# A change to a kernel

A Trainium2 kernel in raw Bass. Each change is traced through the code before it is run; then its result is given, and at the end why.

## The inputs

From the reference program:

~~~python
kernel_name = 'mk_adj_resnorm_d2_adj_r2_4db42d'
_drawn_inputs = setup_inputs
def setup_inputs(seed: int=0):
    np.random.seed(seed)
    _w = jnp.asarray
    def _rec_inputs():
        import jax
        import jax.numpy as jnp
        _gk = jax.random.key(seed)
        x = -0.0002928 + 1 * jax.random.normal(jax.random.fold_in(_gk, 1), (4096, 256), jnp.float32)
        _w = (1.0 + jnp.arange(4096, dtype=jnp.float32)) ** (-0.5)
        _w = _w / _w.mean()
        _pij = jnp.clip(0.00195312 * _w[:, None] * _w[None, :], 0.0, 1.0)
        _a = jax.random.uniform(jax.random.fold_in(_gk, 2), (4096, 4096)) < _pij
        adj = _a.astype(jnp.int32)
        return (x, adj)
    x, adj = _rec_inputs()
    def _L0_gnn_setup():
        import jax, jax.numpy as jnp
        import numpy as np
        EPS = 1e-08
        key = jax.random.key(seed)
        k1, k2, k3 = jax.random.split(key, 3)
        N, IN_DIM, OUT_DIM = (4096, 256, 256)
        h = jax.random.normal(k1, (N, IN_DIM), dtype=jnp.float32)
        adj = jax.random.randint(k2, (N, N), 0, 2, dtype=jnp.int32)
        W = jax.random.normal(k3, (OUT_DIM, IN_DIM), dtype=jnp.float32) * (1.0 / np.sqrt(IN_DIM))
        return {'h': h, 'adj': adj, 'W': W}
    _L0_gnn_all = _L0_gnn_setup()
    _L0_gnn_in = {k: v for k, v in _L0_gnn_all.items() if k in ('W',)}
    del _L0_gnn_all
    def _L1_gnn_setup():
        import jax, jax.numpy as jnp
        import numpy as np
        N, D_IN, D_OUT = (4096, 256, 256)
        key = jax.random.key(seed)
        ks = jax.random.split(key, 8)
        scale_in = 1.0 / np.sqrt(D_IN)
        scale_cat = 1.0 / np.sqrt(2 * D_OUT)
        return {'x': jax.random.normal(ks[0], (N, D_IN), dtype=jnp.float32), 'adj': jax.random.randint(ks[1], (N, N), 0, 2, dtype=jnp.int32), 'W_self': jax.random.uniform(ks[2], (D_IN, D_OUT), jnp.float32, -scale_in, scale_in), 'b_self': jax.random.uniform(ks[3], (D_OUT,), jnp.float32, -scale_in, scale_in), 'W_nb': jax.random.uniform(ks[4], (D_IN, D_OUT), jnp.float32, -scale_in, scale_in), 'b_nb': jax.random.uniform(ks[5], (D_OUT,), jnp.float32, -scale_in, scale_in), 'W_comb': jax.random.uniform(ks[6], (2 * D_OUT, D_OUT), jnp.float32, -scale_cat, scale_cat), 'b_comb': jax.random.uniform(ks[7], (D_OUT,), jnp.float32, -scale_cat, scale_cat)}
    _L1_gnn_all = _L1_gnn_setup()
    _L1_gnn_in = {k: v for k, v in _L1_gnn_all.items() if k in ('W_self', 'b_self', 'W_nb', 'b_nb', 'W_comb', 'b_comb')}
    del _L1_gnn_all
    return {'x': x, 'adj': adj, 'L0_gnn_W': _L0_gnn_in['W'], 'L1_gnn_W_self': _L1_gnn_in['W_self'], 'L1_gnn_b_self': _L1_gnn_in['b_self'], 'L1_gnn_W_nb': _L1_gnn_in['W_nb'], 'L1_gnn_b_nb': _L1_gnn_in['b_nb'], 'L1_gnn_W_comb': _L1_gnn_in['W_comb'], 'L1_gnn_b_comb': _L1_gnn_in['b_comb']}
def setup_inputs(seed=0):
    import zlib
    import numpy as np
    out = dict(_drawn_inputs(seed))
    spreads = {}
    factors = {'L1_gnn_b_self': 6.225, 'L1_gnn_b_nb': 5.271, 'L1_gnn_b_comb': 3.169}
    for name, (base, spread) in spreads.items():
        noise = np.random.default_rng([zlib.crc32(name.encode()), seed]).standard_normal(out[name].shape)
        drawn = base * np.exp(spread * noise) if base else spread * noise
        out[name] = jnp.asarray(drawn.astype(out[name].dtype))
    for name, factor in factors.items():
        out[name] = (out[name] * factor).astype(out[name].dtype)
    return out
~~~

## The kernel

This version passes the check below. Parts that the changes do not touch are left out, as marked.

~~~python
from contextlib import ExitStack
import concourse.bass as bass
from concourse import mybir
F32, F16, F8, I32, U8 = (mybir.dt.float32, mybir.dt.float16, mybir.dt.float8e4, mybir.dt.int32,
                          mybir.dt.uint8)
ALU = mybir.AluOpType
ACT = mybir.ActivationFunctionType
AX = mybir.AxisListType
P = 128
N, D = 4096, 256
KD = D // P
NB = N // P
# ... lines 13 to 24 stand in the diff
LN_EPS = 1e-5
UNIT_SCALE = 4096.0
PROB_SCALE = 4096.0
FEAT_RANGE = 16384.0
NORM_SCALE = 2048.0
EPS_MATTERS_BELOW = 0.5
def wait(engine, semaphore, value):
    if not (isinstance(value, int) and value <= 0):
        engine.wait_ge(semaphore, value)
def wait_apart(engine, semaphore, value, passed):
    wait(engine, semaphore, value)
    if not isinstance(value, int):
        engine.sem_inc(passed, 1)
def tiles_before(a):
    pairs = sum(G - 1 - k for k in range(a))
    return GB * a + STEP_TILES * pairs, GB * (a + pairs), (GB * a + STEP_TILES * pairs) // 2
class Steps:
    def __init__(self, engine, semaphore, base):
        self.engine, self.semaphore, self.base, self.count = engine, semaphore, base, 0
    def step(self, instruction):
        instruction.then_inc(self.semaphore, 1)
        self.count += 1
        return self.base + self.count
    def join(self, value):
        self.engine.wait_ge(self.semaphore, value)
def gnn_program(nc, xT, x, adjT, w0T, w_selfT, b_self, w_nbT, b_nb, w_comb, b_comb, out):
    mask_spill = nc.dram_tensor("mask_spill", [G, P, NB, GW], U8, kind="Internal").ap()
# ... lines 52 to 59 left out
    with ctx:
        def sb(name, shape, dt):
            return ctx.enter_context(nc.sbuf_tensor(name, shape, dt))
        def sem(name):
            return ctx.enter_context(nc.semaphore(name))
        big = sb("big", [P, G, GB * (AUG + D) // 2], F32)
        big16 = big[:, :, :].bitcast(F16)
        def wh_of(g):
            return big[:, g, 0:GB * D].rearrange("p (b d) -> p b d", d=D)
# ... lines 69 to 80 left out
        unit = work[:, 4 * GW:8 * GW].bitcast(F16).rearrange("p (r h b d) -> p r h b d", r=2, h=2, b=GB)
# ... lines 82 to 87 left out
        mgroup = sb("mgroup", [P, 2, NB * GW], F8)
        setup_w = mgroup[:, 0, :].bitcast(F32)
        w_selfT_sb = setup_w[:, 0:KD * D].rearrange("p (k n) -> p k n", k=KD)
        w_nbT_sb = setup_w[:, KD * D:2 * KD * D].rearrange("p (k n) -> p k n", k=KD)
        w_comb_sb = setup_w[:, 2 * KD * D:4 * KD * D].rearrange("p (k n) -> p k n", k=2 * KD)
        norm_bc = mgroup[:, 1, :].bitcast(F32)
        w0T_sb = sb("w0T_sb", [P, KD, D], F32)
        mixw = sb("mixw", [P, 2 * KD, D], F32)
        bias_col = sb("bias_col", [P, 2 * KD], F32)
        agg_rows = sb("agg_rows", [P, 2 * D], F32)
        agg = agg_rows[:, :].rearrange("p (r d) -> p r d", r=2)
        bias_wide = agg_rows[:, :].rearrange("p (k m) -> p k m", k=2 * KD)
        bias_comb = sb("bias_comb", [1, D], F32)
        bias_bc = sb("bias_bc", [P, D], F32)
        ident = sb("ident", [P, P], F32)
        ident16 = sb("ident16", [P, P], F16)
        ones = sb("ones", [P, P], F32)
# ... lines 105 to 109 left out
        nsq = sb("nsq", [P, NB], F32)
        nsq_safe = sb("nsq_safe", [P, NB], F32)
        unit_mul = sb("unit_mul", [P, NB], F32)
        rnorm = sb("rnorm", [P, NB], F32)
        norm = sb("norm", [P, NB], F32)
        norm_row = sb("norm_row", [NB, P], F32)
        adj_diag = sb("adj_diag", [P, NB], I32)
        diag_a = sb("diag_a", [P, NB], F32)
        diag_b = sb("diag_b", [P, NB], F32)
        diag_e = sb("diag_e", [P, NB], F32)
        diag_w = sb("diag_w", [P, NB], F32)
# ... lines 121 to 124 left out
        extremes = sb("extremes", [P, 2], F32)
        scale_row = sb("scale_row", [1, 4], F32)
        scales = sb("scales", [P, 2], F32)
        eps_flag = sb("eps_flag", [1, 1], I32)
# ... lines 129 to 136 left out
        ps = ctx.enter_context(nc.psum_tensor("ps", [P, 8, GW], F32))
        def wh_ps(slot, b):
            return ps[:, 2 * slot + b // 2, (b % 2) * D:(b % 2 + 1) * D]
        def unitT_ps(slot, half):
            return ps[:, 4 + 2 * half + slot, :].bitcast(F16).rearrange("p (k i) -> p k i", k=KD)
        def score_ps(tile):
            return ps[:, tile % 2, :]
        def turned_ps(u, width):
            return ps[:, 2 + u, 0:width]
# ... lines 146 to 156 stand in the diff
        xT_loaded = [sem(f"xT_loaded{i}") for i in range(4)]
        setup_loaded = sem("setup_loaded")
        diag_loaded = sem("diag_loaded")
        consts_cleared = sem("consts_cleared")
        consts_ready = sem("consts_ready")
        ones_ready = sem("ones_ready")
        wh_done = sem("wh_done")
        nsq_ready = sem("nsq_ready")
# ... lines 165 to 170 stand in the diff
        unitT_lo_ready = sem("unitT_lo_ready")
        bias_wide_ready = sem("bias_wide_ready")
        setup_done = sem("setup_done")
        setup_copied = sem("setup_copied")
        extremes_ready = sem("extremes_ready")
        extremes_turned = sem("extremes_turned")
        norms_copied = sem("norms_copied")
        norm_row_stored = sem("norm_row_stored")
        norm_bc_loaded = sem("norm_bc_loaded")
        scale_row_ready = sem("scale_row_ready")
        scales_done = sem("scales_done")
        scales_ready = sem("scales_ready")
        flag_ready = sem("flag_ready")
        diag_arg_ready = sem("diag_arg_ready")
        diag_exp_ready = sem("diag_exp_ready")
# ... lines 186 to 188 left out
        mask_stored = [sem(f"mask_stored{i}") for i in range(4)]
# ... lines 190 to 197 left out
        attn_copied = sem("attn_copied")
# ... lines 199 to 201 left out
        x1_ready = sem("x1_ready")
        x1_stored = sem("x1_stored")
        feat_hi_step = sem("feat_hi_step")
        x1_ones_ready = sem("x1_ones_ready")
        summed_ready = sem("summed_ready")
        deg_step = sem("deg_step")
        dve_step = sem("dve_step")
        damp_step = sem("damp_step")
        mgroup_loaded = [sem(f"mgroup_loaded{i}") for i in range(2)]
        xb_loaded = [sem(f"xb_loaded{i}") for i in range(GB)]
        agg_done = sem("agg_done")
        rdeg_ready = sem("rdeg_ready")
        agg_ready = sem("agg_ready")
# ... lines 215 to 223 left out
        def _(sync):
# ... lines 225 to 240 left out
            def store_direct(a, b, m, slot):
                sync.dma_start(mask_spill[a, :, bass.ds(b * GB + 2 * m, 2), :],
                               mask[:, slot, :].bitcast(U8).rearrange("p (s i) -> p s i", s=2)).then_inc(mask_stored[slot], 16)
            def store_turned(a, b, h, slot):
                sync.dma_start(mask_spill[b, :, a * GB:(a + 1) * GB, h * HW:(h + 1) * HW],
                               mask[:, slot, :].bitcast(U8).rearrange("p (s i) -> p s i", s=GB)).then_inc(mask_stored[slot], 16)
# ... lines 247 to 253 left out
            sync.wait_ge(norms_copied, 1)
            sync.dma_start(norm_row_dram[:, :], norm_row[:, :]).then_inc(norm_row_stored, 16)
# ... lines 256 to 264 left out
            def pair(a, b, last):
                u0 = tiles_before(a)[2] + 2
                for m in range(4):
# ... lines 268 to 270 left out
                        store_direct(a, b, m // 2, slot)
                    else:
                        store_turned(a, b, m // 2, slot)
                    if not last:
                        load_unit(a, b + 1, m, slot)
                    elif m < 2:
# ... lines 277 to 282 stand in the diff
                    with sync.Fori(a + 1, G - 1) as b:
                        pair(a, b, False)
                if a < G - 1:
                    pair(a, G - 1, True)
                if a:
# ... lines 288 to 298 stand in the diff
            sync.wait_ge(x1_ready, NB)
            sync.dma_start(x1_spill[G - 1], rows[:, :, :]).then_inc(x1_stored, 16)
            sync.wait_ge(x1_stored, 16 * G)
            def load_xb(ig, q):
                sync.dma_start(xres[:, q, :], x1_spill[ig, :, q, :]).then_inc(xb_loaded[q], 16)
            for q in range(GB):
                load_xb(0, q)
            def finish(ig, slot, last_pair):
                for q in range(GB):
                    wait_apart(sync, y_ready, ig * GB + q + 1, sync_passed)
                    sync.dma_start(out_v[ig * GB + q], rows[:, q, :]).then_inc(y_stored[q], 16)
                    if not (last_pair and slot == 1):
                        load_xb(ig + 1, q)
                if not last_pair:
                    load_mgroup(ig + 2, slot)
            with sync.Fori(0, NPAIR - 1) as pair:
                finish(pair * 2, 0, False)
# ... lines 316 to 321 left out
        def _(pool):
            pool.memset(ident[:, :], 0.0).then_inc(consts_cleared, 1)
            pool.memset(ident16[:, :], 0.0).then_inc(consts_cleared, 1)
            pool.memset(ones[:, :], 1.0).then_inc(ones_ready, 1)
# ... lines 326 to 328 left out
            pool.memset(minus_half[:, :], -0.5).then_inc(ones_ready, 1)
# ... lines 330 to 333 left out
            pool.wait_ge(ones_ready, 2)
            pool.dma_start(w_selfT_sb, w_selfT.rearrange("(k p) n -> p k n", p=P)).then_inc(setup_loaded, 16)
            pool.dma_start(w_nbT_sb, w_nbT.rearrange("(k p) n -> p k n", p=P)).then_inc(setup_loaded, 16)
            pool.dma_start(w_comb_sb, w_comb.rearrange("(k p) n -> p k n", p=P)).then_inc(setup_loaded, 16)
            with nc.allow_non_contiguous_dma(reason="biases as columns, the diagonal: single elements"):
                pool.dma_start(bias_col[:, 0:KD], b_self.rearrange("(k p) -> p k", p=P)).then_inc(setup_loaded, 16)
                pool.dma_start(bias_col[:, KD:2 * KD], b_nb.rearrange("(k p) -> p k", p=P)).then_inc(setup_loaded, 16)
                pool.dma_start(bias_comb[:, :], b_comb.rearrange("(a n) -> a n", a=1)).then_inc(setup_loaded, 16)
                pool.dma_start(adj_diag[:, :], adj_diag_v).then_inc(diag_loaded, 16)
            def norms(g):
                cols = slice(g * GB, (g + 1) * GB)
                pool.wait_ge(nsq_ready, g + 1)
                pool.tensor_tensor(nsq_safe[:, cols], nsq[:, cols], tiny[:, :], ALU.add).then_inc(pool_step, 1)
# ... lines 347 to 349 left out
                pool.tensor_tensor(norm[:, cols], nsq[:, cols], rnorm[:, cols], ALU.mult).then_inc(pool_step, 1)
                pool.wait_ge(pool_step, g * 3 + 3)
                pool.tensor_tensor(unit_mul[:, cols], rnorm[:, cols], unit_scale[:, :], ALU.mult).then_inc(norm_ready, 1)
            for g in range(G):
                norms(g)
            def inv_std(b, q):
                pool.wait_ge(moments_ready, b + 1)
                pool.tensor_tensor(var_eps[:, q:q + 1], meanvar[:, q, 1:2], ln_eps[:, :], ALU.add).then_inc(pool_step, 1)
                pool.wait_ge(pool_step, PHASE0_POOL + 1 + b)
                pool.tensor_tensor(rstd[:, q:q + 1], var_eps[:, q:q + 1], minus_half[:, 0:1], ALU.pow).then_inc(rstd_ready, 1)
            with pool.Fori(0, 2 * G) as ig:
                for q in range(GB):
                    inv_std(ig * GB + q, q)
        @block.scalar
        def _(act):
            def squares(g):
                act.wait_ge(wh_copied, g + 1)
                wait(act, nsq_ready, g)
                for b in range(GB):
                    ins = act.activation(rows[:, b, :], wh_of(g)[:, b, :], ACT.Square,
                                         accum_out=nsq[:, g * GB + b:g * GB + b + 1])
                ins.then_inc(nsq_ready, 1)
# ... lines 372 to 388 stand in the diff
                wait_apart(act, score_done, t + 1, act_passed)
                with act.If(eps_matters == 1):
                    wait_apart(act, score_damped, f + 1, act_passed)
                wait(act, prob_ready, t - GB + 1)
                act.activation(expo[:, r, :], score_ps(r), ACT.Exp, scale=1.0 / (UNIT_SCALE * UNIT_SCALE)).then_inc(exp_ready, 1)
            def heads(t, s):
                act.wait_ge(prob_ready, t + 1)
                wait(act, attn_done, t - GB + 1)
                act.activation(prob_hi[:, s, :], prob[:, s, :], ACT.Copy, scale=PROB_SCALE).then_inc(prob_hi_ready, 1)
            def unit_mask(u_slot, s, stored):
                wait_apart(act, mask_stored[u_slot], stored, act_passed)
                act.activation(mask[:, u_slot, :], prob[:, s:s + 2, :].rearrange("p r i -> p (r i)"), ACT.Sign,
                               saturate=False).then_inc(mask_ready, 1)
            def diagonal(a):
                t0, f0, u0 = tiles_before(a)
# ... lines 404 to 411 left out
            def pair(a, b):
                t0, f0, u0 = (first + more for first, more in zip(tiles_before(a), (GB, GB, 2)))
# ... lines 414 to 418 left out
                    if j in (2, 3):
                        exponentials(tile(j + 2), n * GB + (f0 + j), j)
                    heads(tile(j), j % GB)
                    if j % 2:
                        m = j // 2
                        unit_mask((u0 + m) % 4, (j - 1) % GB, n * 16 + 16 * ((u0 + m) // 4))
# ... lines 425 to 430 stand in the diff
                        pair(a, b)
                if a < G - 1:
                    pair(a, G - 1)
            def mean_and_transposes(b, slot):
                act.wait_ge(agg_done, b + 1)
                act.wait_ge(rdeg_ready, b + 1)
                wait(act, tr_done, b - 1)
                act.activation(agg[:, slot, :], agg_ps(slot, D), ACT.Copy, scale=rdeg[:, slot:slot + 1]).then_inc(agg_ready, 1)
                act.wait_ge(tr_done, b + 1)
                wait(act, dense_done, b - 1)
                act.activation(trT[:, slot].rearrange("p k i -> p (k i)"), tr_ps(slot), ACT.Copy).then_inc(tr_ready, 1)
            mean_and_transposes(0, 0)
            mean_and_transposes(1, 1)
            with act.Fori(1, NB // 2) as h:
                mean_and_transposes(h * 2, 0)
# ... lines 446 to 469 stand in the diff
                                                   in1=unit[:, g % 2, 0, b, :], op0=ALU.mult, op1=ALU.subtract)
                ins.then_inc(unit_ready, 1)
# ... lines 472 to 505 stand in the diff
                grp = bass.ds(g * GB, GB)
                dve.tensor_scalar(feat_hi[:, grp, 0:D], wh_of(g), scales[:, 0:1], None, ALU.mult).then_inc(feat_hi_step, 1)
                dve.wait_ge(feat_hi_step, g + 1)
# ... lines 509 to 516 stand in the diff
                    dve.wait_ge(score_done, t + 1)
                    n_i = norm_bc[:, a * GW:(a + 1) * GW]
                    n_j = norm[:, bass.ds(jb, 1)]
                    dve.tensor_scalar(damp[:, 0, :], n_i, n_j, COS_EPS, ALU.mult, ALU.add).then_inc(damp_step, 1)
                    dve.wait_ge(damp_step, f * 3 + 1)
                    dve.reciprocal(damp[:, 1, :], damp[:, 0, :]).then_inc(damp_step, 1)
                    dve.wait_ge(damp_step, f * 3 + 2)
                    dve.scalar_tensor_tensor(out=damp[:, 0, :], in0=n_i, scalar=n_j, in1=damp[:, 1, :],
                                             op0=ALU.mult, op1=ALU.mult).then_inc(damp_step, 1)
                    dve.wait_ge(damp_step, f * 3 + 3)
                    dve.tensor_tensor(score_ps(r), score_ps(r), damp[:, 0, :], ALU.mult).then_inc(score_damped, 1)
            def mask_direct(t, f, r, s, u, u_slot, loaded):
                dve.wait_ge(exp_ready, f + 1)
                dve.wait_ge(adj_loaded[u_slot], loaded)
                wait(dve, prob_hi_ready, t - GB + 1)
                wait(dve, mask_ready, u - 1)
                dve.scalar_tensor_tensor(out=prob[:, s, :], in0=adj_sb[:, u_slot, (s % 2) * GW:(s % 2 + 1) * GW], scalar=0.0,
                                         in1=expo[:, r, :], op0=ALU.is_gt, op1=ALU.mult).then_inc(prob_ready, 1)
            def mask_turned(t, s, u, u_slot, loaded):
                dve.wait_ge(score_done, t + 1)
                dve.wait_ge(adj_loaded[u_slot], loaded)
                wait(dve, prob_hi_ready, t - GB + 1)
                wait(dve, mask_ready, u - 1)
                dve.scalar_tensor_tensor(out=prob[:, s, :], in0=adj_sb[:, u_slot, (s % 2) * GW:(s % 2 + 1) * GW], scalar=0.0,
                                         in1=score_ps(s), op0=ALU.is_gt, op1=ALU.mult).then_inc(prob_ready, 1)
            def tails(t, s):
                dve.wait_ge(prob_hi_ready, t + 1)
                dve.wait_ge(prob_ready, t + 1)
                dve.scalar_tensor_tensor(out=prob_lo[:, s, :], in0=prob[:, s, :], scalar=PROB_SCALE, in1=prob_hi[:, s, :],
                                         op0=ALU.mult, op1=ALU.subtract).then_inc(prob_lo_ready, 1)
            def turned_out(a, b, h, t):
                wait_apart(dve, attn_done, t + 1, dve_passed)
                for u in range(2):
                    to = partial_of(b)[:, 2 * h + u, :]
                    if a == 0:
                        ins = dve.tensor_copy(to, turned_ps(u, D + 1))
                    else:
                        ins = dve.tensor_tensor(to, to, turned_ps(u, D + 1), ALU.add)
                    ins.then_inc(turned_copied, 1)
            def attention_out(a, t):
                dve.wait_ge(attn_done, t + 1)
                for q in range(GB):
                    dve.scalar_tensor_tensor(out=summed[:, q, 0:D + 1], in0=feat_hi[:, a * GB + q, 0:D + 1],
                                             scalar=diag_w[:, a * GB + q:a * GB + q + 1], in1=attn_ps(q, D + 1),
                                             op0=ALU.mult, op1=ALU.add).then_inc(attn_copied, 1)
# ... lines 562 to 609 left out
            def pair(a, b, first, between):
# ... lines 611 to 615 left out
                for j in range(STEP_TILES):
                    u = u0 + j // 2
                    loaded = n * 16 + 16 * (u // 4 + 1)
                    if j == 3 and not first:
# ... lines 620 to 627 left out
                        mask_turned(tile(j), j % GB, n * 4 + u, u % 4, loaded)
                    if j:
                        tails(tile(j - 1), (j - 1) % GB)
                    if between:
                        between.pop(0)()
                tails(tile(STEP_TILES - 1), GB - 1)
# ... lines 634 to 639 stand in the diff
                if a + 1 + len(unrolled) < G - 1:
                    with dve.Fori(a + 1 + len(unrolled), G - 1) as b:
                        pair(a, b, False, None)
                if a < G - 1:
                    pair(a, G - 1, a == G - 2, between)
                for piece in between:
                    piece()
                last_direct = tiles_before(a + 1)[0] - (3 if a < G - 1 else 1)
# ... lines 648 to 651 left out
            after_layer0 = chain.base + chain.count
            def invert_degree(b, slot):
                dve.wait_ge(agg_done, b + 1)
                wait(dve, agg_ready, b - 1)
                dve.tensor_scalar(deg[:, slot:slot + 1], agg_ps(slot, D + 1)[:, D:D + 1], 1.0, NORM_SCALE,
                                  ALU.max, ALU.mult).then_inc(deg_step, 1)
                dve.wait_ge(deg_step, b + 1)
                dve.reciprocal(rdeg[:, slot:slot + 1], deg[:, slot:slot + 1]).then_inc(rdeg_ready, 1)
            def dense_out(b, ig, q):
                steps = Steps(dve, dve_step, b * 2 + after_layer0)
                dve.wait_ge(dense_done, b + 1)
                dve.tensor_tensor(summed[:, q, 0:D], dense_ps(q % 2), bias_bc[:, :], ALU.add).then_inc(dense_read, 1)
                dve.wait_ge(dense_read, b + 1)
                dve.wait_ge(xb_loaded[q], (ig + 1) * 16)
                steps.join(steps.step(dve.scalar_tensor_tensor(
                    out=summed[:, q, 0:D], in0=summed[:, q, 0:D], scalar=0.0, in1=xres[:, q, :], op0=ALU.max, op1=ALU.add)))
                wait_apart(dve, dve_step, steps.step(dve.bn_stats(stats[:, q, :], summed[:, q, 0:D])), dve_passed)
                dve.bn_aggr(meanvar[:, q, :], stats[:, q, :]).then_inc(moments_ready, 1)
            def finish(b, ig, q):
                dve.wait_ge(rstd_ready, NB + b + 1)
                wait(dve, y_stored[q], ig * 16)
                dve.tensor_scalar(rows[:, q, :], summed[:, q, 0:D], meanvar[:, q, 0:1], rstd[:, q:q + 1],
                                  ALU.subtract, ALU.mult).then_inc(y_ready, 1)
            dve.wait_ge(setup_copied, 3)
# ... lines 676 to 690 left out
        def _(pe):
            def project(g):
                pe.wait_ge(xT_loaded[g % 4], 16 * (g // 4 + 1))
                wait(pe, wh_copied, g - 1)
                for b in range(GB):
                    for k in range(KD):
                        ins = pe.matmul(wh_ps(g % 2, b), xT_sb[:, g % 4, k, b * P:(b + 1) * P], w0T_sb[:, k, :],
                                        start=(k == 0), stop=(k == KD - 1))
                ins.then_inc(wh_done, 1)
            def turn_units(g):
                pe.wait_ge(unit_ready, g + 1)
                wait(pe, unitT_hi_ready, g - 1)
                wait(pe, unitT_lo_ready, g - 1)
                for half in range(2):
                    for b in range(GB):
                        for k in range(KD):
                            ins = pe.transpose(unitT_ps(g % 2, half)[:, k, b * P:(b + 1) * P],
                                               unit[:, g % 2, half, b, k * P:(k + 1) * P], ident16[:, :])
# ... lines 709 to 723 stand in the diff
                tgt = slice(a * GW, (a + 1) * GW)
                for k in range(KD):
                    pe.matmul(score_ps(j), unitT_hi[:, k, src], unitT_lo[:, k, tgt], start=(k == 0), stop=False)
# ... lines 727 to 752 stand in the diff
                wait(pe, prob_ready, t - 1)
                for s in range(2):
                    for u in range(2):
                        ins = pe.transpose(score_ps(j)[:, (2 * s + u) * P:(2 * s + u + 1) * P],
                                           expo[:, 2 * h + u, (2 * qp + s) * P:(2 * qp + s + 1) * P], ident[:, :])
                ins.then_inc(score_done, 1)
            def add_up(acc, s, cols, jb, start, stop):
                pe.matmul(acc(D + 1), prob_hi[:, s, cols], feat_hi[:, jb, 0:D + 1], start=start, stop=False)
                pe.matmul(acc(D), prob_hi[:, s, cols], feat_lo[:, jb, :], start=False, stop=False)
                return pe.matmul(acc(D + 1), prob_lo[:, s, cols], feat_hi[:, jb, 0:D + 1], start=False, stop=stop)
            def attend_direct(a, jb, t, s, start, stop):
                pe.wait_ge(prob_lo_ready, t + 1)
                for q in range(GB):
                    if start:
                        wait(pe, attn_copied, (a - 1) * GB + q + 1)
                    ins = add_up(lambda w: attn_ps(q, w), s, slice(q * P, (q + 1) * P), jb, start, stop)
                ins.then_inc(attn_done, 1)
            def attend_turned(a, t, s, qp, copied):
                pe.wait_ge(prob_lo_ready, t + 1)
                if qp == 0:
                    wait(pe, turned_copied, copied)
                for r in range(2):
                    for u in range(2):
                        ins = add_up(lambda w: turned_ps(u, w), s, slice((2 * r + u) * P, (2 * r + u + 1) * P),
                                     a * GB + 2 * qp + r, qp == 0 and r == 0, qp == 1 and r == 1)
                ins.then_inc(attn_done, 1)
# ... lines 779 to 808 left out
            def pair(a, b, last):
# ... lines 810 to 823 left out
            for a in range(G):
                diagonal(a)
                if a == 0:
                    pair(0, 1, False)
                if a < G - 2:
                    with pe.Fori(max(a + 1, 2), G - 1) as b:
                        pair(a, b, False)
                if a < G - 1:
# ... lines 832 to 857 stand in the diff
                wait(pe, tr_ready, b - 1)
                slot = q % 2
                for k in range(KD):
                    pe.transpose(tr_ps(slot)[:, k * P:(k + 1) * P], xres[:, q, k * P:(k + 1) * P], ident[:, :])
                for k in range(KD):
                    ins = pe.transpose(tr_ps(slot)[:, (KD + k) * P:(KD + k + 1) * P], agg[:, slot, k * P:(k + 1) * P], ident[:, :])
                ins.then_inc(tr_done, 1)
            def dense(b, ig, q):
                pe.wait_ge(tr_ready, b + 1)
                wait(pe, dense_read, b - 1)
                for k in range(2 * KD):
                    ins = pe.matmul(dense_ps(q % 2), trT[:, q % 2, k, :], mixw[:, k, :], start=(k == 0), stop=(k == 2 * KD - 1))
                ins.then_inc(dense_done, 1)
            def layer1_pair(pair, first):
                for half in range(2):
# ... lines 873 to 885 stand in the diff
            turn(NB - 1, G - 1, GB - 1)
            dense(NB - 1, G - 1, GB - 1)
def kernel(x, adj, L0_gnn_W, L1_gnn_W_self, L1_gnn_b_self, L1_gnn_W_nb, L1_gnn_b_nb, L1_gnn_W_comb, L1_gnn_b_comb):
    import numpy as np
    import concourse.bacc as bacc
    from concourse.bass_utils import run_bass_kernel_spmd
# ... lines 892 to 910 left out
~~~

## The check

Each version is built for the chip and then run in the instruction-level simulator with its race detector on. The run must end, and the outputs must be finite and agree with the reference within bounds. A version can fail by a data race, a semaphore race, a deadlock, NaN or inf, wrong values, a read of memory that it has not written, or a refusal by the build. The simulator fills memory that was never written with NaN and refuses most reads of bytes that still belong to an earlier tile. The race detector takes semaphore waits and drains, with what follows from them, as order. Queue order serves between TensorE's matmuls and transposes, except in the row-tile case below; on another engine it does not order a compute instruction's write after an earlier compute instruction's read, whatever the distance. It also counts as data races, when nothing orders them, two engines on one PSUM bank and 32-partition quadrant, reads included; two matmuls from different row tiles of one tiling mode into one bank and quadrant; and two Pool instructions in which different Q7 cores both read or both write the same 16 partitions, the cores being counted from each operand's start partition. A wait on an engine's compute instruction covers its earlier compute instructions. Most reads of SBUF or PSUM bytes last written under another tensor's name are refused, padding included.

## Change 1, to the kernel above

~~~diff
--- before.py
+++ after.py
@@ -13,12 +13,12 @@
 GB = 4
 G = NB // GB
 GW = GB * P
-CH = NB // GB
 NPAIR = G // 2
 HW = GW // 2
 STEP_TILES = 2 * GB
 DIRECT = {0: 0, 1: 1, 4: 2, 5: 3}
 TURNED = {2: (0, 0), 3: (0, 1), 6: (1, 0), 7: (1, 1)}
+MGROUP0_STEP = 4
 AHEAD = 3
 AUG = D + 2
 COS_EPS = 1e-8
@@ -146,11 +146,11 @@
         def attn_ps(q, width):
             return ps[:, 4 + q, 0:width]
         def agg_ps(slot, width):
-            return ps[:, 4 + slot, 0:width]
+            return ps[:, 2 + slot, 0:width]
         def tr_ps(slot):
             return ps[:, slot, :]
         def dense_ps(slot):
-            return ps[:, 2 + slot, 0:D]
+            return ps[:, 4 + slot, 0:D]
         sync_passed, act_passed, dve_passed = sem("sync_passed"), sem("act_passed"), sem("dve_passed")
         pe_passed, pool_passed = sem("pe_passed"), sem("pool_passed")
         w0_loaded = sem("w0_loaded")
@@ -165,6 +165,7 @@
         wh_copied = sem("wh_copied")
         pool_step = sem("pool_step")
         norm_ready = sem("norm_ready")
+        unit_hi_ready = sem("unit_hi_ready")
         unit_ready = sem("unit_ready")
         unitT_done = sem("unitT_done")
         unitT_hi_ready = sem("unitT_hi_ready")
@@ -277,6 +278,8 @@
                         load_direct(a + 1, a + 1, m, slot)
                     elif a + 2 < G:
                         load_unit(a + 1, a + 2, m - 2, slot)
+            def load_mgroup(ig, slot):
+                sync.dma_start(mgroup[:, slot, :].bitcast(U8), mask_spill[ig].rearrange("p b i -> p (b i)")).then_inc(mgroup_loaded[slot], 16)
             for a in range(G):
                 diagonal(a)
                 if a < G - 2:
@@ -288,11 +291,13 @@
                     sync.wait_ge(x1_ready, a * GB)
                     sync.dma_start(x1_spill[a - 1], rows[:, :, :]).then_inc(x1_stored, 16)
                 sync.dma_start(xres[:, :, :], x_v[a]).then_inc(xres_loaded, 16)
+                if a == MGROUP0_STEP:
+                    for i in range(4):
+                        sync.wait_ge(mask_stored[i], 16 * ((tiles_before(1)[2] + 3 - i) // 4))
+                    sync.wait_ge(setup_done, 1)
+                    load_mgroup(0, 0)
             for i in range(4):
-                sync.wait_ge(mask_stored[i], 16 * (G * CH * 2 // 4))
-            def load_mgroup(ig, slot):
-                sync.dma_start(mgroup[:, slot, :].bitcast(U8), mask_spill[ig].rearrange("p b i -> p (b i)")).then_inc(mgroup_loaded[slot], 16)
-            load_mgroup(0, 0)
+                sync.wait_ge(mask_stored[i], 16 * (G * NB // 2 // 4))
             sync.wait_ge(norm_bc_loaded, 16)
             sync.wait_ge(prob_ready, NB * G)
             load_mgroup(1, 1)
@@ -372,17 +377,26 @@
             def unitT_out(g):
                 act.wait_ge(unitT_done, g + 1)
                 act.activation(unitT_hi[:, :, g * GW:(g + 1) * GW], unitT_ps(g % 2, 0), ACT.Copy).then_inc(unitT_hi_ready, 1)
+            def unit_heads(g):
+                act.wait_ge(norm_ready, g + 1)
+                wait(act, unitT_done, g - 1)
+                for b in range(GB):
+                    ins = act.activation(unit[:, g % 2, 0, b, :], wh_of(g)[:, b, :], ACT.Copy,
+                                         scale=unit_mul[:, g * GB + b:g * GB + b + 1])
+                ins.then_inc(unit_hi_ready, 1)
             squares(0)
+            squares(1)
+            unit_heads(0)
+            act.wait_ge(setup_done, 1)
+            act.activation(mixw[:, 0:KD, :], ps[:, 5, :].rearrange("p (k n) -> p k n", k=KD), ACT.Copy).then_inc(setup_copied, 1)
+            act.activation(mixw[:, KD:2 * KD, :], ps[:, 7, :].rearrange("p (k n) -> p k n", k=KD), ACT.Copy).then_inc(setup_copied, 1)
+            act.activation(bias_bc[:, :], ps[:, 6, 0:D], ACT.Copy).then_inc(setup_copied, 1)
             for g in range(1, G):
-                squares(g)
+                if g + 1 < G:
+                    squares(g + 1)
+                unit_heads(g)
                 unitT_out(g - 1)
             unitT_out(G - 1)
-            act.wait_ge(setup_done, 1)
-            act.activation(mixw[:, 0:KD, :], ps[:, 2, :].rearrange("p (k n) -> p k n", k=KD), ACT.Copy).then_inc(setup_copied, 1)
-            act.activation(mixw[:, KD:2 * KD, :], ps[:, 3, :].rearrange("p (k n) -> p k n", k=KD), ACT.Copy).then_inc(setup_copied, 1)
-            act.activation(bias_bc[:, :], ps[:, 4, 0:D], ACT.Copy).then_inc(setup_copied, 1)
-            act.wait_ge(diag_arg_ready, 1)
-            act.activation(diag_e[:, :], diag_a[:, :], ACT.Exp).then_inc(diag_exp_ready, 1)
             act.wait_ge(flag_ready, 1)
             eps_matters = act.value_load(eps_flag[0:1, 0:1], min_val=0, max_val=1)
             def exponentials(t, f, r):
@@ -425,6 +439,8 @@
             for a in range(G):
                 diagonal(a)
                 if a == 0:
+                    act.wait_ge(diag_arg_ready, 1)
+                    act.activation(diag_e[:, :], diag_a[:, :], ACT.Exp).then_inc(diag_exp_ready, 1)
                     pair(0, 1)
                 if a < G - 2:
                     with act.Fori(max(a + 1, 2), G - 1) as b:
@@ -446,24 +462,19 @@
                 mean_and_transposes(h * 2 + 1, 1)
         @block.vector
         def _(dve):
-            dve.wait_ge(setup_loaded, 16 * 6)
-            dve.wait_ge(ones_ready, 2)
-            for k in range(2 * KD):
-                ins = dve.tensor_scalar(bias_wide[:, k, :], ones[:, :], bias_col[:, k:k + 1], None, ALU.mult)
-            ins.then_inc(bias_wide_ready, 1)
+            def widen_biases():
+                dve.wait_ge(setup_loaded, 16 * 6)
+                dve.wait_ge(ones_ready, 2)
+                for k in range(2 * KD):
+                    ins = dve.tensor_scalar(bias_wide[:, k, :], ones[:, :], bias_col[:, k:k + 1], None, ALU.mult)
+                ins.then_inc(bias_wide_ready, 1)
             def copy_wh(g):
                 dve.wait_ge(wh_done, g + 1)
                 dve.tensor_copy(wh_of(g).rearrange("p (a b) d -> p a (b d)", a=2),
                                 ps[:, 2 * (g % 2):2 * (g % 2) + 2, :]).then_inc(wh_copied, 1)
-            def split_units(g):
-                dve.wait_ge(norm_ready, g + 1)
+            def unit_tails(g):
+                dve.wait_ge(unit_hi_ready, g + 1)
                 dve.wait_ge(wh_copied, g + 1)
-                wait(dve, unitT_done, g - 1)
-                for b in range(GB):
-                    ins = dve.tensor_scalar(unit[:, g % 2, 0, b, :], wh_of(g)[:, b, :],
-                                            unit_mul[:, g * GB + b:g * GB + b + 1], None, ALU.mult)
-                ins.then_inc(dve_step, 1)
-                dve.wait_ge(dve_step, g + 1)
                 for b in range(GB):
                     ins = dve.scalar_tensor_tensor(out=unit[:, g % 2, 1, b, :], in0=wh_of(g)[:, b, :],
                                                    scalar=unit_mul[:, g * GB + b:g * GB + b + 1],
@@ -472,34 +483,30 @@
             def unitT_out(g):
                 dve.wait_ge(unitT_done, g + 1)
                 dve.tensor_copy(unitT_lo[:, :, g * GW:(g + 1) * GW], unitT_ps(g % 2, 1)).then_inc(unitT_lo_ready, 1)
+            chain = Steps(dve, dve_step, 0)
             copy_wh(0)
+            copy_wh(1)
+            widen_biases()
             for g in range(G):
-                if g + 1 < G:
+                if g == G - 1:
+                    dve.wait_ge(norm_ready, G)
+                    dve.reduce_max(extremes[:, 0:1], norm[:, :], AX.X)
+                    dve.tensor_reduce(extremes[:, 1:2], norm[:, :], AX.X, ALU.min).then_inc(extremes_ready, 1)
+                if 0 < g < G - 1:
                     copy_wh(g + 1)
-                split_units(g)
-                if g:
+                unit_tails(g)
+                if 0 < g < G - 1:
                     unitT_out(g - 1)
-            unitT_out(G - 1)
-            chain = Steps(dve, dve_step, G)
-            dve.reduce_max(extremes[:, 0:1], norm[:, :], AX.X)
-            dve.tensor_reduce(extremes[:, 1:2], norm[:, :], AX.X, ALU.min).then_inc(extremes_ready, 1)
-            chain.join(chain.step(dve.tensor_scalar(diag_b[:, :], nsq[:, :], COS_EPS, None, ALU.add)))
-            chain.join(chain.step(dve.reciprocal(diag_w[:, :], diag_b[:, :])))
-            dve.tensor_tensor(diag_a[:, :], nsq[:, :], diag_w[:, :], ALU.mult).then_inc(diag_arg_ready, 1)
             dve.wait_ge(extremes_turned, 1)
-            dve.tensor_copy(norm_row[:, :], ps[0:NB, 5, 2 * P:3 * P]).then_inc(norms_copied, 1)
-            dve.reduce_max(scale_row[0:1, 2:3], ps[0:1, 5, 0:P], AX.X)
-            chain.join(chain.step(dve.tensor_reduce(scale_row[0:1, 3:4], ps[0:1, 5, P:2 * P], AX.X, ALU.min)))
-            dve.tensor_scalar(eps_flag[0:1, :], scale_row[0:1, 3:4], EPS_MATTERS_BELOW, None, ALU.is_lt).then_inc(flag_ready, 1)
+            dve.reduce_max(scale_row[0:1, 2:3], ps[0:1, 2, 0:P], AX.X)
+            chain.join(chain.step(dve.tensor_reduce(scale_row[0:1, 3:4], ps[0:1, 2, P:2 * P], AX.X, ALU.min)))
             chain.join(chain.step(dve.tensor_scalar(scale_row[0:1, 1:2], scale_row[0:1, 2:3], 1e-30, 1.0 / FEAT_RANGE, ALU.max, ALU.mult)))
             dve.reciprocal(scale_row[0:1, 0:1], scale_row[0:1, 1:2]).then_inc(scale_row_ready, 1)
+            dve.tensor_scalar(eps_flag[0:1, :], scale_row[0:1, 3:4], EPS_MATTERS_BELOW, None, ALU.is_lt).then_inc(flag_ready, 1)
+            dve.tensor_copy(norm_row[:, :], ps[0:NB, 2, 2 * P:3 * P]).then_inc(norms_copied, 1)
+            unitT_out(G - 2)
             dve.wait_ge(scales_done, 1)
-            dve.tensor_copy(scales[:, :], ps[:, 5, 3 * P:3 * P + 2]).then_inc(scales_ready, 1)
-            dve.wait_ge(diag_loaded, 16)
-            chain.join(chain.step(dve.tensor_scalar(diag_b[:, :], adj_diag[:, :], 0.0, -PROB_SCALE, ALU.is_gt, ALU.mult)))
-            dve.wait_ge(diag_exp_ready, 1)
-            chain.join(chain.step(dve.scalar_tensor_tensor(out=diag_w[:, :], in0=diag_b[:, :], scalar=PROB_SCALE,
-                                                           in1=diag_e[:, :], op0=ALU.add, op1=ALU.mult)))
+            dve.tensor_copy(scales[:, :], ps[:, 3, 0:2]).then_inc(scales_ready, 1)
             dve.memset(feat_hi[:, :, D:D + 1], 1.0)
             dve.wait_ge(scales_ready, 1)
             def split_features(g):
@@ -509,8 +516,18 @@
                 dve.scalar_tensor_tensor(out=feat_lo[:, grp, :], in0=wh_of(g), scalar=scales[:, 0:1],
                                          in1=feat_hi[:, grp, 0:D], op0=ALU.mult, op1=ALU.subtract).then_inc(feat_ready, 1)
             split_features(0)
+            unitT_out(G - 1)
             dve.wait_ge(flag_ready, 1)
             eps_matters = dve.value_load(eps_flag[0:1, 0:1], min_val=0, max_val=1)
+            def diagonal_weights():
+                chain.join(chain.step(dve.tensor_scalar(diag_b[:, :], nsq[:, :], COS_EPS, None, ALU.add)))
+                chain.join(chain.step(dve.reciprocal(diag_w[:, :], diag_b[:, :])))
+                dve.tensor_tensor(diag_a[:, :], nsq[:, :], diag_w[:, :], ALU.mult).then_inc(diag_arg_ready, 1)
+                dve.wait_ge(diag_loaded, 16)
+                chain.join(chain.step(dve.tensor_scalar(diag_b[:, :], adj_diag[:, :], 0.0, -PROB_SCALE, ALU.is_gt, ALU.mult)))
+                dve.wait_ge(diag_exp_ready, 1)
+                chain.join(chain.step(dve.scalar_tensor_tensor(out=diag_w[:, :], in0=diag_b[:, :], scalar=PROB_SCALE,
+                                                               in1=diag_e[:, :], op0=ALU.add, op1=ALU.mult)))
             def damping(a, jb, t, f, r):
                 with dve.If(eps_matters == 1):
                     dve.wait_ge(norm_bc_loaded, 16)
@@ -634,6 +651,8 @@
             between = []
             for a in range(G):
                 diagonal(a, between)
+                if a == 0:
+                    diagonal_weights()
                 unrolled = list(range(a + 1, G - 1))[:2 if a else 1]
                 for b in unrolled:
                     pair(a, b, b == a + 1, between)
@@ -709,15 +728,24 @@
                 ins.then_inc(unitT_done, 1)
             pe.wait_ge(w0_loaded, 16)
             pe.wait_ge(consts_ready, 2)
-            project(0)
-            project(1)
-            for g in range(G):
-                if g + 2 < G:
-                    project(g + 2)
+            for g in range(3):
+                project(g)
+            pe.wait_ge(setup_loaded, 16 * 6)
+            for part, w in ((0, w_selfT_sb), (1, w_nbT_sb)):
+                for h in range(KD):
+                    for k in range(KD):
+                        pe.matmul(ps[:, 5 + 2 * part, h * D:(h + 1) * D], w[:, k, h * P:(h + 1) * P],
+                                  w_comb_sb[:, part * KD + k, :], start=(k == 0), stop=(k == KD - 1))
+            pe.wait_ge(bias_wide_ready, 1)
+            for k in range(2 * KD):
+                pe.matmul(ps[:, 6, 0:D], bias_wide[:, k, :], w_comb_sb[:, k, :], start=(k == 0), stop=False)
+            pe.matmul(ps[:, 6, 0:D], ones[0:1, :], bias_comb[0:1, :], start=False, stop=True).then_inc(setup_done, 1)
+            project(3)
+            pe.wait_ge(setup_copied, 3)
+            for g in range(G - 1):
                 turn_units(g)
-            pe.wait_ge(wh_copied, G)
-            pe.wait_ge(unitT_hi_ready, G)
-            pe.wait_ge(unitT_lo_ready, G)
+                if g + 4 < G:
+                    project(g + 4)
             def direct_scores(a, jb, t, j):
                 wait(pe, prob_ready, t - 1)
                 src = bass.ds(jb * P, P)
@@ -727,26 +755,21 @@
                     pe.matmul(score_ps(j), unitT_hi[:, k, src], unitT_hi[:, k, tgt], start=False, stop=False)
                     ins = pe.matmul(score_ps(j), unitT_lo[:, k, src], unitT_hi[:, k, tgt], start=False, stop=(k == KD - 1))
                 ins.then_inc(score_done, 1)
+            pe.wait_ge(wh_copied, G)
+            pe.wait_ge(extremes_ready, 1)
+            pe.transpose(ps[0:1, 2, 0:P], extremes[:, 0:1], ident[:, :])
+            pe.transpose(ps[0:1, 2, P:2 * P], extremes[:, 1:2], ident[:, :])
+            pe.transpose(ps[0:NB, 2, 2 * P:3 * P], norm[:, :], ident[:, :]).then_inc(extremes_turned, 1)
+            turn_units(G - 1)
+            pe.wait_ge(unitT_hi_ready, 1)
+            pe.wait_ge(unitT_lo_ready, 1)
             direct_scores(0, 0, 0, 0)
+            pe.wait_ge(scale_row_ready, 1)
+            pe.matmul(ps[:, 3, 0:2], ones[0:1, :], scale_row[0:1, 0:2], start=True, stop=True).then_inc(scales_done, 1)
             direct_scores(0, 1, 1, 1)
-            pe.wait_ge(extremes_ready, 1)
-            pe.transpose(ps[0:1, 5, 0:P], extremes[:, 0:1], ident[:, :])
-            pe.transpose(ps[0:1, 5, P:2 * P], extremes[:, 1:2], ident[:, :])
-            pe.transpose(ps[0:NB, 5, 2 * P:3 * P], norm[:, :], ident[:, :]).then_inc(extremes_turned, 1)
-            pe.wait_ge(setup_loaded, 16 * 6)
-            pe.wait_ge(bias_wide_ready, 1)
-            for part, w in ((0, w_selfT_sb), (1, w_nbT_sb)):
-                for h in range(KD):
-                    for k in range(KD):
-                        pe.matmul(ps[:, 2 + part, h * D:(h + 1) * D], w[:, k, h * P:(h + 1) * P],
-                                  w_comb_sb[:, part * KD + k, :], start=(k == 0), stop=(k == KD - 1))
-            for k in range(2 * KD):
-                pe.matmul(ps[:, 4, 0:D], bias_wide[:, k, :], w_comb_sb[:, k, :], start=(k == 0), stop=False)
-            pe.matmul(ps[:, 4, 0:D], ones[0:1, :], bias_comb[0:1, :], start=False, stop=True).then_inc(setup_done, 1)
-            pe.wait_ge(scale_row_ready, 1)
-            pe.matmul(ps[:, 5, 3 * P:3 * P + 2], ones[0:1, :], scale_row[0:1, 0:2], start=True, stop=True).then_inc(scales_done, 1)
+            pe.wait_ge(unitT_hi_ready, G)
+            pe.wait_ge(unitT_lo_ready, G)
             pe.wait_ge(scales_ready, 1)
-            pe.wait_ge(setup_copied, 3)
             pe.wait_ge(norms_copied, 1)
             def turned_scores(t, j, h, qp, f):
                 pe.wait_ge(exp_ready, f + 1)
@@ -832,26 +855,31 @@
                     pair(a, G - 1, True)
             pe.wait_ge(prob_ready, G * NB)
             pe.wait_ge(turned_copied, G * (G - 1) * 2)
-            pe.wait_ge(x1_ones_ready, G)
-            def aggregate(pair, b, ig, q, slot, first, tail):
-                if q == 0:
-                    pe.wait_ge(mgroup_loaded[slot], pair * 16 + 16)
-                if first:
-                    if b == 0:
-                        pe.wait_ge(attn_copied, NB)
-                if not (isinstance(b, int) and b < 2):
-                    wait_apart(pe, agg_ready, b - 1, pe_passed)
-                for jb in range(NB):
-                    if first and b == 0 and jb % GB == 0:
-                        pe.wait_ge(x1_ready, jb + GB)
+            def add_neighbours(slot, q, blocks, tails):
+                for jb in blocks:
                     lhsT = mgroup[:, slot, jb * GW + q * P:jb * GW + (q + 1) * P]
                     pe.matmul(agg_ps(q % 2, D + 1), lhsT, x1_hi_of(jb // GB)[:, jb % GB, 0:D + 1], start=(jb == 0), stop=False)
                     ins = pe.matmul(agg_ps(q % 2, D), lhsT, x1_lo_of(jb // GB)[:, jb % GB, :], start=False, stop=(jb == NB - 1))
-                    if jb == NB // 4 and tail is not None:
-                        turn(*tail)
-                    if jb == NB * 3 // 4 and tail is not None:
-                        dense(*tail)
-                ins.then_inc(agg_done, 1)
+                    if jb in tails:
+                        tails[jb]()
+                return ins
+            def first_blocks():
+                pe.wait_ge(mgroup_loaded[0], 16)
+                for g in range(G - 1):
+                    pe.wait_ge(x1_ready, (g + 1) * GB)
+                    pe.wait_ge(x1_ones_ready, g + 1)
+                for q in range(2):
+                    add_neighbours(0, q, range(NB - GB), {})
+                pe.wait_ge(x1_ready, NB)
+                pe.wait_ge(x1_ones_ready, G)
+                for q in range(2):
+                    add_neighbours(0, q, range(NB - GB, NB), {}).then_inc(agg_done, 1)
+                pe.wait_ge(attn_copied, NB)
+            def aggregate(pair, b, ig, q, slot, tails):
+                if q == 0:
+                    pe.wait_ge(mgroup_loaded[slot], pair * 16 + 16)
+                wait_apart(pe, agg_ready, b - 1, pe_passed)
+                add_neighbours(slot, q, range(NB), tails).then_inc(agg_done, 1)
             def turn(b, ig, q):
                 pe.wait_ge(agg_ready, b + 1)
                 pe.wait_ge(xb_loaded[q], (ig + 1) * 16)
@@ -873,13 +901,15 @@
                     ig = pair * 2 + half
                     for q in range(GB):
                         b = ig * GB + q
-                        if q:
-                            tail = (b - 1, ig, q - 1)
-                        elif first and half == 0:
-                            tail = None
-                        else:
-                            tail = (b - 1, ig - 1, GB - 1)
-                        aggregate(pair, b, ig, q, half, first, tail)
+                        before = (b - 1, ig, q - 1) if q else (b - 1, ig - 1, GB - 1)
+                        if not first or b > 2:
+                            aggregate(pair, b, ig, q, half, {NB // 4: lambda: turn(*before), NB * 3 // 4: lambda: dense(*before)})
+                        elif b == 1:
+                            first_blocks()
+                        elif b == 2:
+                            aggregate(pair, b, ig, q, half,
+                                      {NB // 8: lambda: turn(0, 0, 0), NB * 3 // 8: lambda: dense(0, 0, 0),
+                                       NB * 5 // 8: lambda: turn(1, 0, 1), NB * 7 // 8: lambda: dense(1, 0, 1)})
             layer1_pair(0, True)
             with pe.Fori(1, NPAIR) as pair:
                 layer1_pair(pair, False)
~~~

### Trace

1. The diff, hunk by hunk.
- Constants: `CH` goes, `MGROUP0_STEP = 4` comes.
- PSUM views: `agg_ps` moves to banks 2,3 and `dense_ps` to banks 4,5; `tr_ps` stays on 0,1.
- New semaphore `unit_hi_ready`.
- Sync: `load_mgroup(0, 0)` moves into the `a == 4` trip; the final wait is rewritten.
- ACT: `unit_heads` writes the high half of `unit`; setup copies read banks 5,7,6; the diagonal Exp moves after `diagonal(0)`.
- DVE: `split_units` becomes `unit_tails`; `chain` starts at 0; the statistics read banks 2,3; `diagonal_weights` is called after `diagonal(0)`.
- PE phase 0: setup matmuls move forward, `project` runs up to four ahead, and the first scores start before all transposes are copied.
- PE layer 1: `first_blocks` adds b=0 and b=1 together; tails 0 and 1 run inside b=2.

2. Constants and sync. `G * NB // 2 // 4` = 32, as was `G * CH * 2 // 4`, so the final wait stays 512. Any use of `CH` in omitted lines cannot be seen. For the early load, `tiles_before(1)[2]` is (4+56)//2 = 30. The a=0 stores are 2 for the diagonal and 4 for each of 7 pairs: 30. Slot counts are 33//4=8, 32//4=8, 31//4=7, 30//4=7, total 30. `store_turned(a, b, ...)` writes `mask_spill[b]` with b above a, so group 0 gets only the a=0 stores, and they are all covered.

3. Can two stores on one slot mix their increments of 16? `unit_mask` waits `mask_stored[u_slot]` before rewriting a mask slot, so the next store on that slot follows the full previous count. The Trainium skill's DMA page warns that two in-flight DMAs sharing a semaphore can fill a count early; this gating keeps one per slot in flight.

4. Who else owns `mgroup[:, 0]`? The setup weights live there. Their last readers are the PE setup matmuls, and `sync.wait_ge(setup_done, 1)` stands before the load; PE had waited `setup_loaded`. `norm_bc` is slot 1, whose load still waits `prob_ready` at its full count.

5. Setup banks. PE writes 5,7 and 6. `project` uses 0-3. `turn_units(0)` uses banks 4 and 6, after `pe.wait_ge(setup_copied, 3)`. In bank 5 the h=1 start clears written bits, but the h=0 group has finished, so nothing adds later. ACT reads after `setup_done`. No collision.

6. Phase 0 for deadlock. PE: project 0,1,2 (project 2 needs `wh_copied` 1), setup needs DVE `widen_biases`, which follows `copy_wh(1)`. project(3) needs `wh_copied` 2. ACT: squares 0,1, heads 0, then `setup_done`. DVE: `unit_tails(0)` needs `unit_hi_ready` 1, available before ACT's setup wait.
Middle, g=3: DVE `copy_wh(4)` needs project(4), issued after turn_units(0). ACT squares(4) waits `wh_copied` 5, from that copy, then heads(3) needs `unitT_done` 2. DVE tails(3) follows.
Last: project(7) comes after turn_units(3). turn_units(6) needs hi and lo counts 5; DVE reaches lo 5 at g=5. At g=7 DVE waits `norm_ready` 8, emits the extremes, runs tails(7) after ACT heads(7), and then waits `extremes_turned`; PE gives this after turn_units(6). turn_units(7) needs lo 6, done at g=6. No cycle.

7. The `unit` halves. ACT heads(g) rewrites slot g%2 after `unitT_done` g-1. For g=2 that is 1: PE had waited `unit_ready` 1, so both DVE's read of the high half and PE's transposes are past. DVE tails wait `unit_hi_ready`, which inherits this order, so removing DVE's own `unitT_done` wait leaves no hole. `unit_mul` and, for DVE, `nsq` reach readers through `norm_ready`.

8. Statistics and first scores. Bank 2 transposes follow `wh_copied` G, so project(7) in banks 2,3 has been copied. DVE reads bank 2 while PE writes 5,7 and 0. The scale result goes to bank 3 after `scale_row_ready`. `direct_scores(0,0,...)` and `(0,1,...)` read columns 0:512 only; one `unitT_hi_ready` and one `unitT_lo_ready` increment cover group 0. Before later groups and attention in banks 4-7 come the waits for G. `norms_copied` and `scales_ready` precede turned work in banks 2,3. DVE's `unitT_out(7)` follows `split_features(0)`, which needs only `scales_done`, already issued by PE without that copy.

9. `dve_step`: the G increments of `split_units` went together with the base G. Chain steps count in program order: 2 in the statistics, then later steps including 4 in `diagonal_weights`. `after_layer0` derives from the same chain. The reciprocal, the flag and the row-1 maximum each follow a join. This agrees.

10. Diagonal weights. DVE runs diagonal(0), signals `diag_arg_ready`, waits `diag_exp_ready`; ACT answers after its diagonal(0). Does ACT's diagonal need DVE's pair work? Its body is omitted. The printed `heads` and `exponentials` need masks that DVE's diagonal makes, and the damping branch is taken only for norms below 0.5, which 256-wide normal rows do not give. No reader of `diag_w` can be in the empty `between` of the first call.

11. `first_blocks`. Banks 2,3 held `turned_ps`; `turned_copied` = 8*7*2 = 112 = 28 pairs × 4 copies is waited first. Bank 2 gets q=0 and bank 3 q=1, so the interleaved groups do not clear each other's bits. Groups 0-6 need `x1_ready` 28 and `x1_ones_ready` 7, the last group 32 and 8. The producers of x1 sit in omitted lines, but the same two semaphores guard the reads. Banks 4,5 for `dense` follow `attn_copied` NB at the end.

12. Layer 1 start. b=1 gives `agg_done` 1 and 2. b=2 waits `agg_ready` 1, so bank 2 is read by ACT, and by DVE through `rdeg_ready`. At jb 4 turn(0), 12 dense(0), 20 turn(1) needing `agg_ready` 2 (ACT's mean 1 needs `tr_ready` 0 work already queued, `tr_done` 0), 28 dense(1). ACT passes mean 0 once turn(0) is done, then mean 1. DVE's order for inverse and dense output is omitted; either natural interleaving advances. b=3 waits `agg_ready` 2 and carries tail 2. The lambda reads `before` within the same call, so late binding does no harm; the symbolic pair short-circuits `b > 2`. `tails` keys 4,12,20,28 precede jb 31, whose matmul is returned for the increment.

13. Weighing. No fault stands out. The riskiest access is the early `mgroup` slot 0 load over the setup weights and ahead of the other masks; `setup_done` and the exact 8,8,7,7 counts close it. The remaining risk lies in omitted order inside the diagonals and in the x1 producers. The forecast is a pass.

Verdict before the run: it passes the check (chance of passing: 80 in 100).

### Result

The version passed the check.

## Why change 1 passed

A near version failed with a data race:

~~~text
PsumBankConflict: PSUM bank conflict (core 0): PE WRITE(ps) and the earlier DVE READ(ps) both use PSUM bank 2, partitions 0-31, and nothing orders them: the earlier instruction is DVE instruction #58 and engine PE is only synchronized with DVE instructions through #56.
Prior Instruction I-2792 : DVE TensorCopy out=[dt.float32@norm_row_set:[[128, 32], [1, 128]]] in=[dt.float32@ps_set+1280:[[4096, 32], [1, 128]]]  update:S[norms_copied]++1
[cut]
~~~

From that version to this one:

~~~diff
--- before.py
+++ after.py
@@ -507,5 +507,5 @@
             unitT_out(G - 2)
             dve.wait_ge(scales_done, 1)
-            dve.tensor_copy(scales[:, :], ps[:, 2, 3 * P:3 * P + 2]).then_inc(scales_ready, 1)
+            dve.tensor_copy(scales[:, :], ps[:, 3, 0:2]).then_inc(scales_ready, 1)
             dve.memset(feat_hi[:, :, D:D + 1], 1.0)
             dve.wait_ge(scales_ready, 1)
@@ -766,5 +766,5 @@
             direct_scores(0, 0, 0, 0)
             pe.wait_ge(scale_row_ready, 1)
-            pe.matmul(ps[:, 2, 3 * P:3 * P + 2], ones[0:1, :], scale_row[0:1, 0:2], start=True, stop=True).then_inc(scales_done, 1)
+            pe.matmul(ps[:, 3, 0:2], ones[0:1, :], scale_row[0:1, 0:2], start=True, stop=True).then_inc(scales_done, 1)
             direct_scores(0, 1, 1, 1)
             pe.wait_ge(unitT_hi_ready, G)
~~~

The easiest place to break is bank 2 after the statistics. PE puts the extremes and the norms there, and DVE reads them. The change moves `dve.tensor_copy(norm_row[:, :], ps[0:NB, 2, 2 * P:3 * P])` behind the reciprocal that increments `scale_row_ready`. PE's `pe.wait_ge(scale_row_ready, 1)` therefore no longer covers that read.

What keeps it right is the target of the next matmul, `pe.matmul(ps[:, 3, 0:2], ...)`, with DVE reading `ps[:, 3, 0:2]`. Bank 3 last held a projection, and `pe.wait_ge(wh_copied, G)` has passed its copy. The next printed PE writer of bank 2, the turned work, comes after `pe.wait_ge(norms_copied, 1)`.

The near version put the scale into `ps[:, 2, 3 * P:3 * P + 2]`. Its message names DVE's TensorCopy to `norm_row` and a PE write, both in bank 2. PE was synchronized only through #56, likely the reciprocal; the copy is #58. The columns were disjoint. The deciding rule, from the message and the Trainium skill's PSUM page, is that two engines conflict by bank and quadrant.

In the earlier kernel both shared bank 5 safely, because the `norm_row` copy preceded the instruction that raised `scale_row_ready`.

On a chip. No chip run of this version is shown, and a pass in the simulator leaves that open.

The trace in hindsight. The forecast was right. Step 8 decided it, though only in part: it recorded that the scale result goes to bank 3 after `scale_row_ready`, and that `norms_copied` precedes the turned work. It did not ask whether `scale_row_ready` still covers the moved `norm_row` copy, and step 13 named the early `mgroup` load as riskiest instead.

Recounted: 30 stores split as 8, 8, 7, 7; final mask wait 512; `turned_copied` 112; two chain steps in the statistics and four in `diagonal_weights`; tails at 4, 12, 20, 28.

Steps 10, 11 and 12 rested partly on left-out bodies (the diagonals, the x1 producers, DVE's layer 1 order). The pass settles those doubts for the simulated run; the damping branch is not shown as run.

To carry over. When a reordering moves a PSUM read behind the increment that another engine waits on, check every write that this wait releases against the bank of the moved read, even where the columns are disjoint.
